# A change to a kernel

A Trainium2 kernel in raw Bass. Each change is traced through the code before it is run; then its result is given, and at the end why.

## The inputs

From the reference program:

~~~python
kernel_name = 'mk_xattn_ffn_d2_seqx_r4_6e1f30'
~~~

The reference program's inputs, by name, type and shape:

~~~text
x: float32 [16, 128, 256]
ctx_1024: float32 [16, 128, 256]
L0_xattn_igate_kernel: float32 [768, 8]
L0_xattn_igate_bias: float32 [8]
L0_xattn_fgate_kernel: float32 [768, 8]
L0_xattn_fgate_bias: float32 [8]
L0_ffn_gate_w: float32 [256, 8]
L0_ffn_gate_b: float32 [8]
L0_ffn_w1: float32 [8, 256, 1024]
L0_ffn_b1: float32 [8, 1024]
L0_ffn_w2: float32 [8, 1024, 256]
L0_ffn_b2: float32 [8, 256]
L1_xattn_Wq: float32 [256, 256]
L1_xattn_bq: float32 [256]
L1_xattn_Wv: float32 [256, 256]
L1_xattn_bv: float32 [256]
L1_ffn_qweights: int32 [6, 256, 256]
L1_ffn_scales: float32 [6, 256, 16]
L1_ffn_biases: float32 [6, 256]
L1_ffn_lora_a: float32 [6, 32, 256]
L1_ffn_lora_b: float32 [6, 256, 32]
L1_ffn_ln_gamma: float32 [3, 256]
L1_ffn_ln_beta: float32 [3, 256]
~~~

## The kernel

This version passes the check below. Parts that the changes do not touch are left out, as marked.

~~~python
from contextlib import ExitStack
import concourse.bass as bass
from concourse import mybir
P = 128
ALU = mybir.AluOpType
ACT = mybir.ActivationFunctionType
AX = mybir.AxisListType
F32 = mybir.dt.float32
F32R = mybir.dt.float32r
BF16 = mybir.dt.bfloat16
I32 = mybir.dt.int32
U32 = mybir.dt.uint32
# ... lines 13 to 17 left out
def mega_kernel(nc, x, ctx, igate_kernel, igate_bias, fgate_kernel, fgate_bias, gate_w, gate_b,
                w1, b1, w2, b2, Wq, bq, Wv, bv, qweights, scales, biases, lora_a, lora_b,
                ln_gamma, ln_beta, out):
    NB, S, D = x.shape
    NH = igate_kernel.shape[1]
    HD = D // NH
    E, _, FF = w1.shape
# ... lines 25 to 28 left out
    DC, FC = D // P, FF // P
# ... lines 30 to 40 left out
    with ExitStack() as stack:
# ... lines 42 to 47 left out
        def place(name, first, shape, dt=F32):
# ... lines 49 to 199 left out
        bank = [stack.enter_context(nc.psum_tensor(f"bank{i}", [P, 512], F32)) for i in range(8)]
# ... lines 201 to 217 left out
        xvar_ready, xrstd_ready, xn_ready = sem("xvar_ready"), sem("xrstd_ready"), sem("xn_ready")
        x_turned, x_copied = sem("x_turned"), sem("x_copied")
        ctx_turned, ctx_copied = sem("ctx_turned"), sem("ctx_copied")
        gkctx_ready, gates_done, gates_copied = sem("gkctx_ready"), sem("gates_done"), sem("gates_copied")
        gates_tok_done, gates_tok_copied, gates_turned, unscaled_ready, split_ready = (
            sem(n) for n in ("gates_tok_done", "gates_tok_copied", "gates_turned", "unscaled_ready", "split_ready"))
        fabs_ready, fexp_ready, fln_ready, gsum_ready, lim_ready = (
            sem(n) for n in ("fabs_ready", "fexp_ready", "fln_ready", "gsum_ready", "lim_ready"))
        negmax_ready, glim_turned, glim_copied = sem("negmax_ready"), sem("glim_turned"), sem("glim_copied")
        lb_turned, lb_copied, wdeq_ready, wT_done, wT_copied = (
            sem(n) for n in ("lb_turned", "lb_copied", "wdeq_ready", "wT_done", "wT_copied"))
        vT_done, vT_copied = sem("vT_done"), sem("vT_copied")
        qblk_ready, vaug_ready = [sem("qblk_even"), sem("qblk_odd")], sem("vaug_ready")
        maxb_done, qk_done, exp_done, qblk_zeroed, c_ready, cv_done, heads_copied = (
            sem(n) for n in ("maxb_done", "qk_done", "exp_done", "qblk_zeroed", "c_ready", "cv_done", "heads_copied"))
        sq_ready, ms_ready, rms_ready, yh_ready, var2_ready, rstd2_ready, xn2_ready = (
            sem(n) for n in ("sq_ready", "ms_ready", "rms_ready", "yh_ready", "var2_ready", "rstd2_ready", "xn2_ready"))
        xn2_turned, xn2T_copied, logits_done, logits_read, mask_ready, rank_done, rank_read, dest_ready = (
            sem(n) for n in ("xn2_turned", "xn2T_copied", "logits_done", "logits_read", "mask_ready",
                             "rank_done", "rank_read", "dest_ready"))
        topdiff_ready, topexp_ready = sem("topdiff_ready"), sem("topexp_ready")
        vtok_turned, vtok_copied = sem("vtok_turned"), sem("vtok_copied")
        xin_turned, xT_hi_ready, xT_lo_ready, h_done, relu_ready, y_done, y_ready = (
            sem(n) for n in ("xin_turned", "xT_hi_ready", "xT_lo_ready", "h_done", "relu_ready", "y_done", "y_ready"))
        h_hi_act, h_hi_dve, h_lo_ready = sem("h_hi_act"), sem("h_hi_dve"), sem("h_lo_ready")
        gath_zeroed, x2_ready, wtop_ready = sem("gath_zeroed"), sem("x2_ready"), sem("wtop_ready")
        var34_ready, rstd34_ready, xn3_ready, xn3_turned, xn3T_copied, q_done, q_copied = (
            sem(n) for n in ("var34_ready", "rstd34_ready", "xn3_ready", "xn3_turned", "xn3T_copied", "q_done", "q_copied"))
        score_done, smax_ready, attn_ready, attn_turned, attnT_copied, ctxv_done = (
            sem(n) for n in ("score_done", "smax_ready", "attn_ready", "attn_turned", "attnT_copied", "ctxv_done"))
        x3_ready, xn4_ready, xn4_turned, h_ready = (
            sem(n) for n in ("x3_ready", "xn4_ready", "xn4_turned", "h_ready"))
        wT_lo_ready, hg_hi_ready, hg_lo_ready, a_hi_ready, a_lo_ready, shift5_ready = (
            sem(n) for n in ("wT_lo_ready", "hg_hi_ready", "hg_lo_ready", "a_hi_ready", "a_lo_ready", "shift5_ready"))
        w2cur_ready, yf_done, yb_ready, var5_ready, rstd5_ready, zn_ready, zn_turned, a_ready, y2_done = (
            sem(n) for n in ("w2cur_ready", "yf_done", "yb_ready", "var5_ready", "rstd5_ready", "zn_ready",
# ... lines 254 to 260 stand in the diff
        block = stack.enter_context(nc.Block())
        @block.sync
        def _(sp):
            xv = x.rearrange("t p d -> p t d")
            cv = ctx.rearrange("t p d -> p t d")
            for g in range(NG):
                sp.dma_start(xres[:, g * G:(g + 1) * G, :], xv[:, g * G:(g + 1) * G, :]).then_inc(x_in[g], 16)
                sp.dma_start(ctx_tok[:, g * G:(g + 1) * G, :], cv[:, g * G:(g + 1) * G, :]).then_inc(ctx_in[g], 16)
            for at, src in ((B1, b1), (GA, ln_gamma), (BE, ln_beta), (BI, biases)):
                n = src.shape[0] * src.shape[1] // P
                sp.dma_start(rows[at:at + n, :], src.rearrange("n (c p) -> (n c) p", p=P)).then_inc(rows_in, 16)
            sp.dma_start(rows[BQ:BQ + DC, :], bq.rearrange("(c p) -> c p", p=P)).then_inc(rows_in, 16)
            sp.dma_start(rows[BV:BV + DC, :], bv.rearrange("(c p) -> c p", p=P)).then_inc(rows_in, 16)
            sp.dma_start(la_sb[:, :, :], lora_a.rearrange("l r d -> r l d")).then_inc(ffnw_in, 16)
            sp.dma_start(lb_sb[:, :, :, :].rearrange("p l c r -> p (l c) r"),
                         lora_b.rearrange("l (c p) r -> p (l c) r", p=P)).then_inc(ffnw_in, 16)
            sp.dma_start(scale_sb[:, :, :, :].rearrange("p l c s -> p (l c) s"),
                         scales.rearrange("l (c p) s -> p (l c) s", p=P)).then_inc(ffnw_in, 16)
            for l in range(NL):
                if l >= 2:
                    sp.wait_ge(unscaled_ready, l - 1)
                sp.dma_start(wraw[:, l % 2, :, :],
                             qweights[l].rearrange("(c p) d -> p c d", p=P)).then_inc(q_in[l % 2], 16)
            sp.dma_start(router_w[:, :, :], gate_w.rearrange("(c p) e -> p c e", p=P)).then_inc(router_in, 16)
            sp.dma_start(router_b[:, :], gate_b.partition_broadcast(P)).then_inc(router_in, 16)
            sp.dma_start(wq_sb[:, :, :], Wq.rearrange("(c p) n -> p c n", p=P)).then_inc(attnw_in, 16)
            sp.dma_start(wv_sb[:, :, :], Wv.rearrange("(c p) n -> p c n", p=P)).then_inc(attnw_in, 16)
            sp.dma_start(b2_row[:, :, :], b2.partition_broadcast(P)).then_inc(b2_in, 16)
            sp.dma_start(bias_row[:, :, :],
                          biases.rearrange("(n two) d -> n two d", two=2)[:, 0, :].partition_broadcast(P)
                          ).then_inc(biasrow_in, 16)
            def load_w1(e):
                sp.dma_start(w1_raw[:, :, :], w1[bass.ds(e, 1)].rearrange("a (c p) f -> p (a c) f", p=P)).then_inc(w1_in, 16)
            def load_w2(e):
                sp.dma_start(w2_raw[:, :, :], w2[bass.ds(e, 1)].rearrange("a (c p) d -> p (a c) d", p=P)).then_inc(w2_in, 16)
            load_w1(0)
# ... lines 297 to 340 left out
        def _(pool):
# ... lines 342 to 363 left out
            pool.affine_select(out=causal_bf[:, :, :], in_=causal_bf[:, :, :], compare_op=ALU.is_ge, fill=MASKED,
                               base=0, pattern=[[0, HU], [1, P]], channel_multiplier=-1).then_inc(consts, 1)
            pool.affine_select(out=ident_bf[:, :], in_=ident_bf[:, :], compare_op=ALU.not_equal, fill=1.0,
                               base=0, pattern=[[-1, P]], channel_multiplier=1).then_inc(consts, 1)
            for g in range(NG):
                pool.wait_ge(xvar_ready, g + 1)
                pool.tensor_tensor(rstd[:, g * G:(g + 1) * G], veps[:, g * G:(g + 1) * G],
                                   mhalf[:, 0:G], ALU.pow).then_inc(xrstd_ready, 1)
            pool.wait_ge(ctx_in[NG - 1], 16)
            pool.dma_start(slots_dram.rearrange("(p r) d -> p r d", p=P),
                           zero_row[:, :].unsqueeze(1).to_broadcast([P, SLOTS // P, D])).then_inc(slots_zeroed, 16)
            for l in range(NL):
                pool.wait_ge(q_in[l % 2], 16 * (l // 2 + 1))
                if l >= 2:
                    pool.wait_ge(wT_done, l - 1)
                pool.tensor_scalar(wdeq[:, l % 2, :, :], wraw[:, l % 2, :, :], 1.0 / LEVELS, -1.0,
                                   ALU.mult, ALU.add).then_inc(unscaled_ready, 1)
            pool.wait_ge(slots_zeroed, 16)
            def head_rms(b):
                pool.wait_ge(ms_ready, b + 1)
                pool.tensor_tensor(small[:, 4 + b % 2, :], small[:, 2 + b % 2, :], mhalf[:, 0:NH],
                                   ALU.pow).then_inc(rms_ready, 1)
            def norm2(b):
                pool.wait_ge(var2_ready, b + 1)
                pool.tensor_tensor(rstd2[:, b % 2:b % 2 + 1], veps2[:, b % 2:b % 2 + 1], mhalf[:, 0:1],
                                   ALU.pow).then_inc(rstd2_ready, 1)
            def scatter(b):
                pool.wait_ge(dest_ready, b // 2 + 1)
                for k in range(TOP_K):
                    pool.indirect_dma_start(
                        out=slots_dram[:, :],
                        out_offset=bass.IndirectOffsetOnAxis(ap=dest[:, b, k:k + 1], axis=0),
                        in_=xn2[:, b % 8, :], in_offset=None,
                        bounds_check=SLOTS - 1, oob_is_err=False).then_inc(scattered[b % 8], 16)
            for i in range(LAST):
                if 2 <= i < NB + 2:
# ... lines 400 to 407 stand in the diff
                    half = slice(k * H2, (k + 1) * H2)
                    pool.tensor_tensor(w2_lo[:, half, :], w2_raw[:, half, :], w2_hi[:, half, :].bitcast(F32),
                                       ALU.subtract).then_inc(w2_lo_ready, 1)
            with pool.Fori(0, E) as e:
                split_w2(e)
            pool.wait_ge(gath_zeroed, 1)
            for j in range(2):
                pool.wait_ge(y_out[j], 32 * (E // 2))
            def gather(b):
                if b >= 4:
                    pool.wait_ge(x2_ready, b - 3)
                for k in range(TOP_K):
                    pool.indirect_dma_start(
                        out=gath[:, b % 4, k, :], out_offset=None, in_=experts_dram[:, :],
                        in_offset=bass.IndirectOffsetOnAxis(ap=dest[:, b, k:k + 1], axis=0),
                        bounds_check=SLOTS - 1, oob_is_err=False).then_inc(gathered[b % 4], 16)
            for b in range(3):
                gather(b)
            def split_h(q, g):
                for c in range(DC):
                    pool.wait_ge(hg_hi_ready, DC * q + (c + 1))
                    pool.tensor_tensor(hg_lo[:, g % 2, c, :], hT[:, c, g * GT:(g + 1) * GT],
                                       hg_hi[:, g % 2, c, :].bitcast(F32), ALU.subtract).then_inc(hg_lo_ready, 1)
            for i in range(NB + TO_ATTEND):
                pool.wait_ge(var34_ready, i + 1)
                pool.tensor_tensor(rstd34[:, i % 2, :], veps34[:, i % 2, :], mhalf[:, 0:2],
                                   ALU.pow).then_inc(rstd34_ready, 1)
                if i + 3 < NB:
                    gather(i + 3)
                if i == NB - 2:
                    split_h(0, 0)
                if i == NB:
                    split_h(1, 1)
            def roots5(n, g):
                pool.wait_ge(var5_ready, n + 1)
                pool.tensor_tensor(rstd5[:, g % 2, :], veps5[:, g % 2, :], mhalf[:, 0:G],
# ... lines 444 to 458 left out
        def _(act):
# ... lines 460 to 530 left out
                if u >= 2:
                    act.wait_ge(c_ready, u - 1)
                for h in range(HU):
                    col = (HU * (u % 2) + h) * NB + b
                    nc.scalar.activation(decay[:, u % 2, h, :], bank[u % 2][:, h * P:(h + 1) * P], ACT.Exp,
                                         bias=gT[:, col:col + 1]).then_inc(exp_done, 1)
            def heads_from_psum(b):
                act.wait_ge(cv_done, 2 * b + 2)
                if b >= 2:
                    act.wait_ge(yh_ready, b - 1)
                nc.scalar.copy(heads_out[:, b % 2, :, :],
                               bank[4 + b % 2][:, 0:NH * HA].rearrange("p (h d) -> p h d", h=NH)).then_inc(heads_copied, 1)
                act.wait_ge(heads_copied, b + 1)
                if b >= 1:
                    act.wait_ge(ms_ready, b)
                nc.scalar.activation(sq[:, :, :], heads_out[:, b % 2, :, 0:HD], ACT.Square,
                                     scale=float(HD) ** -0.5).then_inc(sq_ready, 1)
            def copy_xn2T(b):
                act.wait_ge(xn2_turned, b + 1)
                if b >= 2:
                    act.wait_ge(logits_done, b - 1)
                nc.scalar.copy(xn2T[:, b % 2, :, :], bank[6][:, 0:D].rearrange("p (c s) -> p c s", c=DC)).then_inc(xn2T_copied, 1)
            def copy_vT(n):
                g, o = n // DC, n % DC
                act.wait_ge(vT_done, n + 1)
                act.wait_ge(cols_ready, 1)
                nc.scalar.activation(vT[:, o, g * GT:(g + 1) * GT], bank[7][:, :], ACT.Identity,
                                     bias=cols[:, BV + o:BV + o + 1]).then_inc(vT_copied, 1)
            def w1_first(e):
                act.wait_ge(w1_in, 16 * e + 16)
                if isinstance(e, int) and e == 0:
                    act.wait_ge(cv_done, 2 * NB)
                else:
                    act.wait_ge(h_done, FC * e)
                for c in range(DC):
                    nc.scalar.copy(w1_hi[:, c, :], w1_raw[:, c, :]).then_inc(w1_hi_ready, 1)
            def copy_vtok(b):
# ... lines 568 to 593 stand in the diff
                for c in range(DC):
                    act.wait_ge(xin_turned, DC * e + (c + 1))
                    nc.scalar.copy(xT_hi[:, c, :], bank[4 + c][:, 0:CAP]).then_inc(xT_hi_ready, 1)
            def w2_first(e, k):
                act.wait_ge(w2_in, 16 * e + 16)
                if k == 0:
                    if isinstance(e, int) and e == 0:
                        act.wait_ge(logits_done, NB)
                    else:
                        act.wait_ge(y_done, MT * e)
                half = slice(k * H2, (k + 1) * H2)
                nc.scalar.copy(w2_hi[:, half, :], w2_raw[:, half, :]).then_inc(w2_hi_ready, 1)
            def hidden(e, j):
                act.wait_ge(b1_ready, e + 1)
                for f in range(FC):
                    act.wait_ge(h_done, FC * e + (f + 1))
                    if not isinstance(e, int) or e or f >= 4:
                        act.wait_ge(h_lo_ready, FC * e + (f + 1) - 4)
                    nc.scalar.activation(h_ring[:, f % 4, :], bank[f % 4][:, 0:CAP], ACT.Relu,
                                         bias=b1_cur[:, j, f:f + 1]).then_inc(relu_ready, 1)
                    if f % 4 == 3:
                        act.wait_ge(relu_ready, FC * e + (f + 1))
                        nc.scalar.copy(h_hi[:, f, :], h_ring[:, f % 4, :]).then_inc(h_hi_act, 1)
                    if f == 1:
                        w2_first(e, 1)
            def expert(e, j, follows=True):
                w2_first(e, 0)
                hidden(e, j)
                if follows:
                    slots_hi(e + 1)
                    w1_first(e + 1)
            slots_hi(0)
            expert(0, 0)
            expert(1, 1)
            with act.Fori(1, E // 2 - 1) as k:
                for j in range(2):
                    expert(2 * k + j, j)
# ... lines 631 to 710 left out
        def _(dve):
# ... lines 712 to 779 left out
            def weigh(u):
                dve.wait_ge(qk_done, u + 1)
                dve.wait_ge(exp_done, HU * (u + 1))
                if u >= 2:
                    dve.wait_ge(cv_done, u - 1)
                vec.tensor_tensor(cmat[:, u % 2, :, :].rearrange("p h s -> p (h s)"), bank[2 + u % 2][:, :],
                                  decay[:, u % 2, :, :].rearrange("p h s -> p (h s)"), ALU.mult).then_inc(c_ready, 1)
# ... lines 787 to 837 left out
            def den_1(b):
                tot = heads_out[:, b % 2, :, HD]
                mark("den_abs", vec.scalar_tensor_tensor(out=den_abs, in0=tot, scalar=-1.0, in1=tot,
                                                         op0=ALU.mult, op1=ALU.max))
            def den_2(b):
                need("den_abs")
                lim = limT[:, :].rearrange("p (h b) -> p b h", h=NH)[:, b, :]
                mark("den", vec.scalar_tensor_tensor(out=den, in0=den_abs, scalar=HEAD_EPS, in1=lim,
                                                     op0=ALU.add, op1=ALU.max))
            def den_3(b):
                need("den")
                mark("den2", vec.tensor_tensor(den2, den, den, ALU.mult))
            def mean_square(b):
                need("den2", "ss")
                vec.scalar_tensor_tensor(out=small[:, 2 + b % 2, :], in0=den2, scalar=HEAD_EPS, in1=ss,
                                         op0=ALU.mult, op1=ALU.add).then_inc(ms_ready, 1)
            def scale_heads(b):
                dve.wait_ge(rms_ready, b + 1)
                vec.tensor_tensor(yh[:, :, :], heads_out[:, b % 2, :, 0:HD],
                                  small[:, 4 + b % 2, :].unsqueeze(2).to_broadcast([P, NH, HD]),
                                  ALU.mult).then_inc(yh_ready, 1)
            def add_heads(b):
                dve.wait_ge(yh_ready, b + 1)
                mark("x1", vec.tensor_tensor(xres[:, b, :], xres[:, b, :], yh[:, :, :].rearrange("p h d -> p (h d)"), ALU.add))
            def stats2(b):
                need("x1")
                mark("bst2", vec.bn_stats(bst2[:, b % 2, :], xres[:, b, :]))
            def aggr2(b):
                need("bst2")
                mark("bag2", vec.bn_aggr(bag2[:, b % 2, :], bst2[:, b % 2, :]))
            def var2(b):
                need("bag2")
                vec.tensor_scalar(veps2[:, b % 2:b % 2 + 1], bag2[:, b % 2, 1:2], LN_EPS, None,
                                  ALU.add).then_inc(var2_ready, 1)
            def norm2(b):
                dve.wait_ge(rstd2_ready, b + 1)
                if b >= 8:
                    dve.wait_ge(scattered[b % 8], 32 * (b // 8))
                vec.tensor_scalar(xn2[:, b % 8, :], xres[:, b, :], bag2[:, b % 2, 0:1], rstd2[:, b % 2:b % 2 + 1],
# ... lines 877 to 882 stand in the diff
                dve.wait_ge(logits_read, j + 1)
                for k in range(2):
                    mark("max", vec.max(top_v[:, 2 * j + k, :], lg[:, k, :]))
            def largest_at(j):
                need("max")
                for k in range(2):
                    mark("at", vec.max_index(top_i[:, 2 * j + k, :], top_v[:, 2 * j + k, :], lg[:, k, :]))
            def chosen_no(j):
                need("at")
                mark("topi", vec.tensor_copy(topi[:, 2 * j:2 * j + 2, :], top_i[:, 2 * j:2 * j + 2, 0:2]))
            def chosen_mask(j):
                need("topi")
                mark("pick", vec.tensor_tensor(pick[:, j % 2, :, :, :].rearrange("p b k e -> p (b k) e"),
                                               expert_no[:, :].unsqueeze(1).to_broadcast([P, 4, E]),
                                               topi[:, 2 * j:2 * j + 2, :].rearrange("p b k -> p (b k)").unsqueeze(2)
                                               .to_broadcast([P, 4, E]), ALU.is_equal))
            def both_masks(j):
                need("pick")
                mark("mask", vec.tensor_tensor(mask_bf[:, j % 2, :, :], pick[:, j % 2, :, 0, :],
                                               pick[:, j % 2, :, 1, :], ALU.add))
            def seen_1(j):
                need("mask")
                vec.tensor_tensor(seen_bf[:, 2 * j + 1, :], seen_bf[:, 2 * j, :], mask_bf[:, j % 2, 0, :],
                                  ALU.add).then_inc(mask_ready, 1)
            def seen_2(j):
                dve.wait_ge(mask_ready, j + 1)
                step(vec.tensor_tensor(seen_bf[:, 2 * j + 2, :], seen_bf[:, 2 * j + 1, :], mask_bf[:, j % 2, 1, :],
                                       ALU.add))
            def rank_1(j):
                dve.wait_ge(rank_done, j + 1)
                ranks = bank[6][:, D + 64:D + 64 + 2 * E].rearrange("p (b e) -> p b e", b=2)
                for k in range(TOP_K):
                    ins = vec.tensor_tensor(picked[:, :, k, :], pick[:, j % 2, :, k, :], ranks, ALU.mult)
                ins.then_inc(rank_read, 1)
            def rank_2(j):
                dve.wait_ge(rank_read, j + 1)
                mark("rank", vec.tensor_reduce(rank[:, :, :], picked[:, :, :, :], AX.X, ALU.add))
            def slot_1(j):
                need("rank")
                two = slice(2 * j, 2 * j + 2)
                step(vec.tensor_scalar(over[:, :, :], rank[:, :, :], float(CAP), DROPPED, ALU.is_gt, ALU.mult))
                mark("slot", vec.scalar_tensor_tensor(out=base[:, :, :], in0=topi[:, two, :], scalar=float(CAP),
                                                      in1=rank[:, :, :], op0=ALU.mult, op1=ALU.add))
                step(vec.tensor_scalar(kept[:, two, :], rank[:, :, :], float(CAP), None, ALU.is_le))
            def slot_2(j):
                need("slot")
                vec.scalar_tensor_tensor(out=dest[:, 2 * j:2 * j + 2, :], in0=base[:, :, :], scalar=-1.0,
                                         in1=over[:, :, :], op0=ALU.add, op1=ALU.add).then_inc(dest_ready, 1)
            def w1_second(e, c):
                dve.wait_ge(w1_hi_ready, DC * e + (c + 1))
                vec.tensor_tensor(w1_lo[:, c, :], w1_raw[:, c, :], w1_hi[:, c, :].bitcast(F32),
                                  ALU.subtract).then_inc(w1_lo_ready, 1)
            link(vec.memset(seen_bf[:, 0, :], 0.0))
            dve.wait_ge(router_in, 32)
# ... lines 937 to 999 stand in the diff
            vec.tensor_tensor(wtop[:, :, 1], top_v[:, :, 1], top_v[:, :, 0], ALU.subtract).then_inc(topdiff_ready, 1)
            dve.wait_ge(topexp_ready, 1)
            link(vec.tensor_scalar(wtop[:, :, 1], wtop[:, :, 0], 1.0, None, ALU.add))
            link(vec.reciprocal(veps[:, 0:NB], wtop[:, :, 1]))
            link(vec.tensor_tensor(wtop[:, :, 1], wtop[:, :, 0], veps[:, 0:NB], ALU.mult))
            link(vec.tensor_copy(wtop[:, :, 0], veps[:, 0:NB]))
            vec.tensor_tensor(wtop[:, :, :], wtop[:, :, :], kept[:, :, :], ALU.mult).then_inc(wtop_ready, 1)
            def slots_lo(e, j):
                vec.tensor_copy(b1_cur[:, j, :], cols[:, bass.ds(B1 + FC * e, FC)]).then_inc(b1_ready, 1)
                for c in range(DC):
                    dve.wait_ge(xT_hi_ready, DC * e + (c + 1))
                    vec.tensor_tensor(xT_lo[:, c, :], bank[4 + c][:, 0:CAP], xT_hi[:, c, :].bitcast(F32),
                                      ALU.subtract).then_inc(xT_lo_ready, 1)
            VEC_HI = [f for f in range(FC) if f % 4 != 3]
            def hidden(e):
                def second(f):
                    if f in VEC_HI:
                        dve.wait_ge(h_hi_dve, len(VEC_HI) * e + (VEC_HI.index(f) + 1))
                    else:
                        dve.wait_ge(h_hi_act, FC // 4 * e + (f // 4 + 1))
                    vec.tensor_tensor(h_lo[:, f, :], h_ring[:, f % 4, :], h_hi[:, f, :].bitcast(F32),
                                      ALU.subtract).then_inc(h_lo_ready, 1)
                for f in range(FC):
                    if f in VEC_HI:
                        dve.wait_ge(relu_ready, FC * e + (f + 1))
                        vec.tensor_copy(h_hi[:, f, :], h_ring[:, f % 4, :]).then_inc(h_hi_dve, 1)
                    if f >= 1:
                        second(f - 1)
                second(FC - 1)
            def result(e, j, m):
                n = P if m < MT - 1 else MTAIL
                dve.wait_ge(y_done, MT * e + (m + 1))
                bb = b2_row[0:n, bass.ds(e, 1), :].rearrange("p a d -> p (a d)")
                vec.tensor_tensor(y_sb[0:n, j, m, :], bank[6 + (MT * j + m) % 2][0:n, 0:D], bb, ALU.add).then_inc(y_ready, 1)
            def expert(e, j, first=False, follows=True):
                hidden(e)
# ... lines 1036 to 1221 left out
        def _(pe):
# ... lines 1223 to 1315 left out
                    pe.wait_ge(wT_lo_ready, NL)
                else:
                    pe.wait_ge(exp_done, HU * (u - 1))
                mm(bank[u % 2][:, :], ident_bf[:, :], causal_bf[:, :, :].rearrange("p h i -> p (h i)"),
                   start=True, stop=False)
                for k, part in enumerate((neg_hi, neg_lo)):
                    ins = mm(bank[u % 2][:, :], seq_sel[:, b:b + 1].to_broadcast([P, P]),
                             part[:, HU * (u % 2):HU * (u % 2 + 1), :].rearrange("p h i -> p (h i)"),
                             start=False, stop=(k == 1))
                ins.then_inc(maxb_done, 1)
            def keys_queries(u):
                b = u // 2
                pe.wait_ge(qblk_ready[u % 2], u // 2 + 1)
                if u >= 2:
                    pe.wait_ge(c_ready, u - 1)
                mm(bank[2 + u % 2][:, :], ctxT[:, u % 2, b * P:(b + 1) * P],
                   qblk[:, u % 4, :, :].rearrange("p h i -> p (h i)"),
                   start=True, stop=True).then_inc(qk_done, 1)
            def values(u):
                b = u // 2
                pe.wait_ge(c_ready, u + 1)
                pe.wait_ge(vaug_ready, b + 1)
                if b >= 2:
                    pe.wait_ge(heads_copied, b - 1)
                else:
                    pe.wait_ge(glim_copied, 1)
                for h in range(HU):
                    hh = HU * (u % 2) + h
                    ins = mm(bank[4 + b % 2][:, hh * HA:(hh + 1) * HA], cmat[:, u % 2, h, :],
                             v_aug[:, b % 2, hh, :], start=True, stop=True)
                ins.then_inc(cv_done, 1)
            def turn_xn2(b):
                pe.wait_ge(xn2_ready, b + 1)
                if b == 0:
                    pe.wait_ge(cols_ready, 1)
                else:
# ... lines 1352 to 1359 stand in the diff
            def logits(b):
                pe.wait_ge(xn2T_copied, b + 1)
                pe.wait_ge(router_in, 32)
                at = D + b % 2 * E
                for c in range(DC):
                    ins = mm(bank[6][:, at:at + E], xn2T[:, b % 2, c, :], router_w[:, c, :],
                             start=(c == 0), stop=(c == DC - 1))
                ins.then_inc(logits_done, 1)
            def ranks(j):
                pe.wait_ge(mask_ready, j + 1)
                dst = bank[6][:, D + 64:D + 64 + 2 * E]
                mm(dst, tri_bf[:, :], mask_bf[:, j % 2, :, :].rearrange("p b e -> p (b e)"), start=True, stop=False)
                mm(dst, ones_bf[:, :], seen_bf[:, 2 * j:2 * j + 2, :].rearrange("p b e -> p (b e)"),
                   start=False, stop=True).then_inc(rank_done, 1)
            def attn_values(n, c):
                g, o = n // DC, n % DC
                if n == 0:
                    pe.wait_ge(attnw_in, 32)
                elif c == 0:
                    pe.wait_ge(vT_copied, n)
                ins = mm(bank[7][:, :], wv_sb[:, c, o * P:(o + 1) * P], ctxT[:, c, g * GT:(g + 1) * GT],
                         start=(c == 0), stop=(c == DC - 1))
                if c == DC - 1:
                    ins.then_inc(vT_done, 1)
            def turn_vT(b):
                pe.wait_ge(vT_copied, DC * (b // G + 1))
                if b >= 2:
                    pe.wait_ge(vtok_copied, b - 1)
                else:
                    pe.wait_ge(heads_copied, NB)
                for c in range(DC):
                    ins = turn(bank[4 + b % 2][:, c * P:(c + 1) * P], vT[:, c, b * P:(b + 1) * P])
                ins.then_inc(vtok_turned, 1)
            max_rows(0)
            for i in range(LAST):
                if 1 <= i <= NB:
# ... lines 1396 to 1417 stand in the diff
                pe.wait_ge(xin_in[j], 16 * e - 16 * j + 32)
                for c in range(DC):
                    if first:
                        pe.wait_ge(vtok_copied, NB)
                    else:
                        pe.wait_ge(xT_lo_ready, DC * e - DC + (c + 1))
                    for m in range(MT):
                        n = P if m < MT - 1 else MTAIL
                        ins = turn(bank[4 + c][:, m * P:m * P + n], xin[0:n, j, m, c * P:(c + 1) * P], n)
                    ins.then_inc(xin_turned, 1)
            def hidden(e, j, first=False):
                pe.wait_ge(w1_lo_ready, DC * e + DC)
                pe.wait_ge(xT_lo_ready, DC * e + DC)
                for f in range(FC):
                    if first and f < 4:
                        pe.wait_ge(exp_done, 2 * NB * HU)
                        pe.wait_ge(c_ready, 2 * NB)
                    else:
                        pe.wait_ge(relu_ready, FC * e + f - 3)
                    dst, fs = bank[f % 4][:, 0:CAP], slice(f * P, (f + 1) * P)
                    for c in range(DC):
                        mm(dst, w1_hi[:, c, fs], xT_hi[:, c, :], start=(c == 0), stop=False)
                        mm(dst, w1_hi[:, c, fs], xT_lo[:, c, :], start=False, stop=False)
                        ins = mm(dst, w1_lo[:, c, fs], xT_hi[:, c, :], start=False, stop=(c == DC - 1))
                    ins.then_inc(h_done, 1)
            def results(e, j, first=False):
                for m in range(MT):
                    n = P if m < MT - 1 else MTAIL
                    if first and m < 2:
                        pe.wait_ge(rank_read, NB // 2)
                        pe.wait_ge(vT_copied, NG * DC)
                    else:
                        pe.wait_ge(y_ready, MT * e + m - 1)
                    dst, ms = bank[6 + (MT * j + m) % 2][0:n, 0:D], slice(m * P, m * P + n)
                    for f in range(FC):
                        if m == 0:
# ... lines 1454 to 1618 left out
~~~

## The check

Each version is built for the chip and then run in the instruction-level simulator with its race detector on. The run must end, and the outputs must be finite and agree with the reference within bounds. A version can fail by a data race, a semaphore race, a deadlock, NaN or inf, wrong values, a read of memory that it has not written, or a refusal by the build. The simulator fills memory that was never written with NaN and refuses most reads of bytes that still belong to an earlier tile. The race detector takes semaphore waits and drains, with what follows from them, as order. Queue order serves between TensorE's matmuls and transposes, except in the row-tile case below; on another engine it does not order a compute instruction's write after an earlier compute instruction's read, whatever the distance. It also counts as data races, when nothing orders them, two engines on one PSUM bank and 32-partition quadrant, reads included; two matmuls from different row tiles of one tiling mode into one bank and quadrant; and two Pool instructions in which different Q7 cores both read or both write the same 16 partitions, the cores being counted from each operand's start partition. A wait on an engine's compute instruction covers its earlier compute instructions. Most reads of SBUF or PSUM bytes last written under another tensor's name are refused, padding included.

## Change 1, to the kernel above

~~~diff
--- before.py
+++ after.py
@@ -254,7 +254,7 @@
                              "zn_turned", "a_ready", "y2_done"))
         b1_ready, affine_ready, memset_done = sem("b1_ready"), sem("affine_ready"), sem("memset_done")
         fin_turned, fin_ready = sem("fin_turned"), sem("fin_ready")
-        LAST = NB + 8
+        LAST = NB + 9
         VTOK_AT = {NB + 2: (0, 1), NB + 3: (2, 3, 4), NB + 4: (5, 6, 7), NB + 5: (8, 9, 10), NB + 6: (11, 12, 13),
                    NB + 7: (14, 15)}
         assert sum(len(v) for v in VTOK_AT.values()) == NB and NG * DC * DC == NB
@@ -400,8 +400,9 @@
                     head_rms(i - 2)
                 if 3 <= i < NB + 3:
                     norm2(i - 3)
-                if 8 <= i:
-                    scatter(i - 8)
+                if 10 <= i:
+                    scatter(i - 10)
+            scatter(NB - 1)
             def split_w2(e):
                 for k in range(2):
                     pool.wait_ge(w2_hi_ready, 2 * e + (k + 1))
@@ -568,26 +569,24 @@
                 act.wait_ge(vtok_turned, b + 1)
                 nc.scalar.copy(v_tok[:, b, :], bank[4 + b % 2][:, 0:D]).then_inc(vtok_copied, 1)
             for i in range(LAST):
+                if 5 <= i < NB + 5:
+                    copy_xn2T(i - 5)
                 if 2 <= i < NB + 2:
                     heads_from_psum(i - 2)
+                if i % DC == 1 and 3 <= i <= NB + 1:
+                    copy_vT(i // DC - 1)
                 if i < NB:
                     decays(2 * i)
                 if i + 1 < NB:
                     query_blocks(2 * i + 2)
                 if i < NB:
                     decays(2 * i + 1)
-                if 4 <= i < NB + 4:
-                    copy_xn2T(i - 4)
                 if i + 1 < NB:
                     v_with_ones(i + 1)
-                if i % DC == 1 and 3 <= i <= NB + 1:
-                    copy_vT(i // DC - 1)
                 for b in VTOK_AT.get(i - 1, ()):
                     copy_vtok(b)
                 if i == NB + 5:
                     w1_first(0)
-            for b in VTOK_AT[LAST - 1]:
-                copy_vtok(b)
             act.wait_ge(topdiff_ready, 1)
             nc.scalar.activation(wtop[:, :, 0], wtop[:, :, 1], ACT.Exp).then_inc(topexp_ready, 1)
             def slots_hi(e):
@@ -877,6 +876,8 @@
                                   ALU.subtract, ALU.mult).then_inc(xn2_ready, 1)
             def add_router_bias(j):
                 dve.wait_ge(logits_done, 2 * j + 2)
+                if j:
+                    dve.wait_ge(rank_done, j)
                 vec.tensor_tensor(lg[:, :, :], bank[6][:, D:D + 2 * E].rearrange("p (b e) -> p b e", b=2),
                                   router_b[:, :].unsqueeze(1).to_broadcast([P, 2, E]), ALU.add).then_inc(logits_read, 1)
             def largest(j):
@@ -937,63 +938,62 @@
             for i in range(LAST):
                 one = 2 <= i < NB + 2
                 two = 3 <= i < NB + 3
-                route = i % 2 == 0 and 6 <= i < NB + 6
-                place = i % 2 == 1 and 7 <= i < NB + 7
-                jr, jp = (i - 6) // 2, (i - 7) // 2
+                route = i % 2 == 1 and 7 <= i < NB + 7
+                place = i % 2 == 1 and 9 <= i < NB + 9
+                jr, jp = (i - 7) // 2, (i - 9) // 2
                 if 0 < 2 * i - 1 < 2 * NB:
                     weigh(2 * i - 1)
-                if 4 <= i < NB + 4:
-                    norm2(i - 4)
-                if route:
-                    add_router_bias(jr)
-                if place:
-                    rank_1(jp)
                 if one:
                     sum_squares(i - 2)
+                    den_1(i - 2)
                 if route:
-                    largest(jr)
-                if one:
-                    den_1(i - 2)
+                    largest_at(jr)
                 if two:
                     scale_heads(i - 3)
-                if route:
-                    largest_at(jr)
                 if one:
                     den_2(i - 2)
+                if route:
+                    chosen_no(jr)
+                if place:
+                    rank_2(jp)
                 if i + 1 < NB:
                     query_blocks(2 * i + 3, (0, 1))
                 if one:
                     den_3(i - 2)
+                if route:
+                    chosen_mask(jr)
+                if place:
+                    slot_1(jp)
                 if two:
                     add_heads(i - 3)
-                if route:
-                    chosen_no(jr)
-                if i < NB:
-                    weigh(2 * i)
                 if one:
                     mean_square(i - 2)
                 if route:
-                    chosen_mask(jr)
+                    both_masks(jr)
+                if place:
+                    slot_2(jp)
+                if 4 <= i < NB + 4:
+                    norm2(i - 4)
+                if route:
+                    seen_1(jr)
                 if two:
                     stats2(i - 3)
+                if i < NB:
+                    weigh(2 * i)
+                if route:
+                    seen_2(jr)
+                if two:
+                    aggr2(i - 3)
+                if i % 2 == 0 and 6 <= i < NB + 6:
+                    add_router_bias((i - 6) // 2)
                 if i + 1 < NB:
                     query_blocks(2 * i + 3, (2, 3))
-                if route:
-                    both_masks(jr)
-                if place:
-                    rank_2(jp)
-                if two:
-                    aggr2(i - 3)
-                if route:
-                    seen_1(jr)
-                if place:
-                    slot_1(jp)
                 if two:
                     var2(i - 3)
-                if route:
-                    seen_2(jr)
-                if place:
-                    slot_2(jp)
+                if i % 2 == 0 and 6 <= i < NB + 6:
+                    largest((i - 6) // 2)
+                if i % 2 == 0 and 8 <= i < NB + 8:
+                    rank_1((i - 8) // 2)
                 if i == NB + 7:
                     w1_second(0, 0)
                     w1_second(0, 1)
@@ -1352,8 +1352,8 @@
                     pe.wait_ge(xn2T_copied, b)
                 if b >= 2 and b % 2 == 0:
                     pe.wait_ge(logits_read, b // 2)
-                if b >= 3 and b % 2 == 1:
-                    pe.wait_ge(rank_read, b // 2)
+                if b >= 4 and b % 2 == 0:
+                    pe.wait_ge(rank_read, b // 2 - 1)
                 for c in range(DC):
                     ins = turn(bank[6][:, c * P:(c + 1) * P], xn2[:, b % 8, c * P:(c + 1) * P])
                 ins.then_inc(xn2_turned, 1)
@@ -1396,22 +1396,22 @@
                     values(2 * i - 2)
                 if i < NB:
                     max_rows(2 * i + 1)
+                if i < NB:
+                    keys_queries(2 * i)
                 if 5 <= i < NB + 5:
                     logits(i - 5)
-                if i % 2 == 1 and 7 <= i < NB + 7:
-                    ranks((i - 7) // 2)
-                if i < NB:
-                    keys_queries(2 * i)
+                if i % 2 == 0 and 8 <= i < NB + 8:
+                    ranks((i - 8) // 2)
                 if 1 <= i <= NB:
                     values(2 * i - 1)
                 if i + 1 < NB:
                     max_rows(2 * i + 2)
-                if 4 <= i < NB + 4:
-                    turn_xn2(i - 4)
                 if i < NB:
                     keys_queries(2 * i + 1)
                 if 1 <= i <= NB:
                     attn_values((i - 1) // DC, (i - 1) % DC)
+                if 4 <= i < NB + 4:
+                    turn_xn2(i - 4)
                 for b in VTOK_AT.get(i, ()):
                     turn_vT(b)
             def turn_slots(e, j, first=False):
~~~

### Trace

1. The hunks in order.
 - LAST goes from NB+8 to NB+9.
 - Pool: scatter lag goes from 8 to 10, plus a trailing `scatter(NB - 1)` (dest, xn2, scattered).
 - ACT: copy_xn2T lag goes from 4 to 5 and moves first; copy_vT moves up; the copy_vtok tail after the loop is removed (banks 4 to 7).
 - DVE: add_router_bias gains a wait on rank_done; the loop is reordered, with routing spread over three trips (lg, pick, mask_bf, picked, rank, bank 6).
 - PE: turn_xn2's rank_read wait moves from odd b to even b; logits, ranks and turn_xn2 are reordered (bank 6).

2. Sizes. VTOK_AT holds 2+3+3+3+3+2 = 16 entries, so NB=16. The two explicit calls w1_second(0,0) and (0,1) suggest DC=2, which with NG*DC*DC=16 gives NG=4. LAST=25, so i runs 0..24.

3. Are all items still covered?
 - Scatter at i=10..24 gives b=0..14, and the trailing call gives 15.
 - copy_vtok uses `VTOK_AT.get(i - 1)`, whose last key 23 is met at i=24, so the removed tail loses nothing.
 - add_router_bias and largest run at even i 6..20 (j 0..7), the mask steps at odd 7..21, ranks and rank_1 at even 8..22, and rank_2 to slot_2 at odd 9..23. Each has eight trips.
 - copy_xn2T runs at 5..20, so b is 0..15.

4. Bank 6 on PE, in order: i=4 turn 0; i=5 logits 0, turn 1; i=6 logits 1, turn 2; i=7 logits 2, turn 3; i=8 logits 3, ranks 0, turn 4; i=10 logits 5, ranks 1, turn 6. ACT reads after turn(b), through `act.wait_ge(xn2_turned, b + 1)`. PE's next access is logits(b), behind `pe.wait_ge(xn2T_copied, b + 1)`. ACT therefore does not meet PE on the bank while it copies.

5. Does a DVE read of bank 6 meet a PE write? Take j=1. add_router_bias(1) waits logits_done>=4 and rank_done>=1, so logits(3) and ranks(0) are complete. PE's next write is turn(4), which waits logits_read>=2 and `pe.wait_ge(rank_read, b // 2 - 1)` = 1. Both DVE reads, add_router_bias(1) and rank_1(0), lie inside that window. For j=0, turn(2) waits logits_read>=1 and no ranks exist yet. The odd turns need no rank_read, since no DVE read is open between an even turn and the next pair of logits.

6. The end of bank 6 has no turn(16) to close the window. ranks(7) at i=22 waits mask_ready>=8, set by seen_1(7) at DVE i=21. That instruction follows add_router_bias(7) and rank_1(6) of i=20 on DVE, and a wait on an engine's compute instruction covers its earlier compute ones. Later, results waits `rank_read, NB // 2` = 8, after rank_1(7). The Trainium skill's PSUM page treats any two engines on one bank and quadrant as a collision, reads included; every such pair here has a wait between.

7. lg is a single buffer, and add_router_bias(j+1) overwrites it after largest_at(j) on the same engine. Queue order does not help a write after a read. The added `dve.wait_ge(rank_done, j)` requires ranks(j-1), which waited mask_ready j from seen_1(j-1), issued after largest_at(j-1). The line does that work.

8. Other routing buffers.
 - picked: rank_1(j+1) waits rank_done j+2, hence seen_1(j+1), which at i=2j+9 stands after rank_2(j). Ordered.
 - pick[j%2]: chosen_mask(j+2) at 2j+11 follows rank_2(j)'s wait for rank_read j+1.
 - mask_bf[j%2]: PE's read is behind rank_done, met by rank_1(j) at 2j+8, before both_masks(j+2).
 - rank, base, over: rank_2(j+1) waits rank_read j+2 from a DVE instruction after slot_2(j).

9. Moved norm2 and den_1. norm2(b) at i=b+4 reads bag2[b%2]; aggr2(b+2) at i=b+5 first does need("bst2"), whose mark comes from stats2(b+2), later than norm2(b). Pool's overwrite of rstd2[b%2] waits var2_ready b+3, also later. den_1(b) follows sum_squares(b); its den_abs overwrite comes after sq_ready, which ACT raised after ms_ready b, past den_2(b-1). The body of sum_squares and the helpers need, mark and step are left out. yh: scale_heads(b) waits rms_ready from mean_square(b), which at i=b+2 still stands after add_heads(b-1).

10. xn2 has eight slots. norm2(8) at DVE i=12 waits scattered[0]>=32 from scatter(0) at Pool i=10, which needs dest_ready>=1 from slot_2(0) at DVE i=9. At Pool i=10 the earlier waits are ms_ready 9 and var2_ready 8, both from DVE i=10. The last case is norm2(15) at i=19, needing scatter(7) at Pool i=17 and dest_ready 4 from DVE i=15. No cycle.

11. Could a middle trip deadlock, say i=12?
 - DVE starts with weigh(23), fed by PE and ACT of trip 11. It then reaches weigh(24), which needs keys_queries(24), values(22) and decays(24).
 - On PE values(22), max_rows(25), keys_queries(24) stand before logits(7). ACT starts with copy_xn2T(7), turned at the end of PE trip 11, then heads_from_psum(10), decays(24).
 - add_router_bias(3) needs logits(7) and ranks(2) of PE trip 12; ranks(2) needs mask_ready 3 from DVE i=11.
 - turn(8) waits norm2(8), logits_read 4 and rank_read 3, all of DVE trip 12; PE issued everything DVE needs earlier. The bodies of query_blocks are left out, but their partners printed here belong to earlier trips.

12. Could the tail deadlock? PE i=19 ends with turn_vT(2,3,4), and turn_vT(4) waits vtok_copied 3, met at ACT i=20. ACT i=20 opens with copy_xn2T(15), needing turn_xn2(15) at PE i=19. The new PE order puts `turn_xn2(i - 4)` before the VTOK_AT loop, so that turn is already issued. PE i=20 waits in turn_vT(7) for copy 5 at ACT i=21, with no copy_xn2T left. copy_vT(n) at i=2n+3 meets vT_done from PE i=2n+2; attn_values(n+1,0) at PE i=2n+3 waits that copy, which stands before decays.

13. xn2T: copy(b) waits logits_done b-1, covering logits(b-2) on the same half. For values, each accumulation group on bank 6 closes before the next start, so clearing the bits harms no partial sum. Placed addresses are left out, so overlays cannot be added up.

14. Weighing. No fault is certain or even possible on the printed lines. The riskiest access is DVE's bank 6 reads next to PE's turn of even b, closed by the logits_read and rank_read waits, with lg closed by the rank_done wait. The forecast is a pass, with residual doubt on unseen overlays and helper bodies.

Verdict before the run: it passes the check (chance of passing: 83 in 100).

### Result

The version passed the check.

## Why change 1 passed

A near version failed with a data race:

~~~text
PsumBankConflict: PSUM bank conflict (core 0): DVE READ(bank6) and the earlier PE WRITE(bank6) both use PSUM bank 6, partitions 0-31, and nothing orders them: the earlier instruction is PE instruction #305 and engine DVE is only synchronized with PE instructions through #303.
Prior Instruction I-5099 :  PE Matmult out=[dt.float32@bank6_set+320:[[512, 128], [1, 16]]] in=[dt.bfloat16@seen_bf_set:[[136, 128], [1, 16]], dt.bfloat16@ones_bf_set:[[128, 128], [1, 128]]] start_tensor_calc=False stop_tensor_calc=True tile_size=(128, 128) tile_position=(0, 0)  update:S[rank_done]++1
[cut]
~~~

From that version to this one:

~~~diff
--- before.py
+++ after.py
@@ -877,4 +877,6 @@
             def add_router_bias(j):
                 dve.wait_ge(logits_done, 2 * j + 2)
+                if j:
+                    dve.wait_ge(rank_done, j)
                 vec.tensor_tensor(lg[:, :, :], bank[6][:, D:D + 2 * E].rearrange("p (b e) -> p b e", b=2),
                                   router_b[:, :].unsqueeze(1).to_broadcast([P, 2, E]), ALU.add).then_inc(logits_read, 1)
~~~

The place most easily broken is bank 6 at the even trips. There PE runs `logits(i - 5)` and then `ranks((i - 8) // 2)`, while DVE runs `add_router_bias((i - 6) // 2)`. For trip j that is `logits(2j+1)`, then `ranks(j-1)`, then the DVE read.

`dve.wait_ge(logits_done, 2 * j + 2)` covers PE only through the logits. The ranks matmuls behind them may still be writing. The columns differ: logits are read from `D`, and ranks go to `D + 64`. Columns do not help, because the check counts two engines on one bank and 32-partition quadrant as a race, and the Trainium skill's PSUM page states the same collision for disjoint columns.

The near version shows it. The earlier access is a write at `bank6_set+320` with 16 columns from `seen_bf_set` and `ones_bf_set`, updating `rank_done`: the second matmul of `ranks`. DVE was synchronized only through #303. The message does not name the reader; likely it is `add_router_bias`, since `rank_1` waits on `rank_done` itself. The added `dve.wait_ge(rank_done, j)` requires `ranks(j-1)` to be complete.

After that, PE's next write, `turn_xn2` of an even b, waits `logits_read` and `rank_read`, so both DVE reads fit before it.

The trace in hindsight. One count is off: step 1 spreads the routing on DVE over three trips, but by step 3's ranges it takes four, i=2j+6 to i=2j+9. Step 5 decided it: "waits logits_done>=4 and rank_done>=1, so logits(3) and ranks(0) are complete" is the needed order.

Steps 7 and 14 weigh the line differently, tying the `rank_done` wait to `lg`. That order holds, but `lg` had another: `logits(2j+1)` follows `turn_xn2(2j+1)`, which waits for `norm2(2j+1)` at DVE i=2j+5, issued after `largest_at(j-1)` of the same trip. The near run shows the line is needed for bank 6.

Offset 320 = D+64 confirms step 2's inferred DC=2. The pass settles, in the simulator, step 9's left-out `sum_squares`, `need` and `mark`, step 11's `query_blocks` and step 13's overlays. The chip was not run.

To carry over. When matmul groups that share a PSUM bank are reordered on PE, check that each other engine's read waits for the last matmul issued into that bank and quadrant before PE's next guarded write, even when the columns are disjoint.
